# Activation transposes for the output projection moved from the tensor and scalar engines to SP-queue DMA transposes, with the handshake among SP, Pool and PE rewritten

A Trainium2 kernel in raw Bass, reviewed for correctness before it was run.

## The reference

~~~python
import numpy as np
import jax
import jax.numpy as jnp
def _softmax(x, axis=-1):
    return jax.nn.softmax(x, axis=axis)
def _gelu(x):
    return jax.nn.gelu(x, approximate=True)
def _silu(x):
    return jax.nn.silu(x)
def _sigmoid(x):
    return jax.nn.sigmoid(x)
def _layernorm(x, axis=-1, eps=1e-05):
    m = jnp.mean(x, axis=axis, keepdims=True)
    v = jnp.var(x, axis=axis, keepdims=True)
    return (x - m) / jnp.sqrt(v + eps)
def _scatter_add(tgt, idx, src, axis=0):
    return tgt.at[idx].add(src)
def _segment_sum(src, seg, n):
    return jax.ops.segment_sum(src, seg, n)
kernel_name = 'mk_xattn_ffn_d1_seqx_r8_db400c'
def setup_inputs(seed: int=0):
    np.random.seed(seed)
    _w = jnp.asarray
    def _rec_inputs():
        import jax
        import jax.numpy as jnp
        _rk = jax.random.key(seed)
        x = 7.22e-05 + 1 * jax.random.normal(jax.random.fold_in(_rk, 1), (4, 256, 256), jnp.float32)
        _lenS = 256 - jax.random.randint(jax.random.fold_in(_rk, 7), (4,), 0, max(1, 256 // 4) + 1, jnp.int32)
        _lenS2 = 256 - jax.random.randint(jax.random.fold_in(_rk, 8), (4,), 0, max(1, 256 // 4) + 1, jnp.int32)
        _ctx_1024P = jax.random.normal(jax.random.fold_in(_rk, 11), (4, 16, 128), jnp.float32)
        _ctx_1024c = jax.random.dirichlet(jax.random.fold_in(_rk, 511), 0.3 * jnp.ones((16,), jnp.float32), (4, 256))
        _ctx_1024t = jnp.einsum('bsk,bkd->bsd', _ctx_1024c, _ctx_1024P)
        _ctx_1024t = _ctx_1024t * jax.lax.rsqrt(jnp.mean(jnp.square(_ctx_1024t)) + 1e-12) * 0.953939
        ctx_1024 = 2.81802e-05 + 1.00001 * (_ctx_1024t + 0.3 * jax.random.normal(jax.random.fold_in(_rk, 611), (4, 256, 128), jnp.float32))
        return (x, ctx_1024)
    x, ctx_1024 = _rec_inputs()
    def _L0_xattn_setup():
        import jax, jax.numpy as jnp
        import numpy as np
        key = jax.random.key(seed)
        ks = jax.random.split(key, 6)
        B, L, N, C, D = (8, 64, 256, 128, 128)
        return {'teacher_logits': jax.random.normal(ks[0], (B, L, N), dtype=jnp.float32), 'teacher_features': jax.random.normal(ks[1], (B, N, C), dtype=jnp.float32), 'Wq': jax.random.normal(ks[2], (D, C), dtype=jnp.float32) * (1.0 / np.sqrt(C)), 'bq': jnp.zeros((D,), dtype=jnp.float32), 'Wk': jax.random.normal(ks[3], (D, C), dtype=jnp.float32) * (1.0 / np.sqrt(C)), 'bk': jnp.zeros((D,), dtype=jnp.float32)}
    _L0_xattn_all = _L0_xattn_setup()
    _L0_xattn_in = {k: v for k, v in _L0_xattn_all.items() if k in ('Wq', 'bq', 'Wk', 'bk')}
    del _L0_xattn_all
    def _L0_ffn_setup():
        import jax, jax.numpy as jnp
        import numpy as np
        D_MODEL = 256
        HIDDEN = 4 * D_MODEL
        B, S = (2, 512)
        def bit_linear(x, w, b):
            gamma_x = jnp.clip(jnp.max(jnp.abs(x), axis=-1, keepdims=True), 1e-05, None)
            scale_x = 127.0 / gamma_x
            x_dq = jnp.clip(jnp.round(x * scale_x), -128.0, 127.0) / scale_x
            x_ste = x + jax.lax.stop_gradient(x_dq - x)
            gamma_w = jnp.clip(jnp.mean(jnp.abs(w)), 1e-05, None)
            w_dq = jnp.clip(jnp.round(w / gamma_w), -1.0, 1.0) * gamma_w
            w_ste = w + jax.lax.stop_gradient(w_dq - w)
            return jnp.einsum('bsd,hd->bsh', x_ste, w_ste) + b
        key = jax.random.key(seed)
        ks = jax.random.split(key, 7)
        std = 0.02
        return {'x': jax.random.normal(ks[0], (B, S, D_MODEL), dtype=jnp.float32), 'gate_w': jax.random.normal(ks[1], (HIDDEN, D_MODEL), dtype=jnp.float32) * std, 'gate_b': jnp.zeros((HIDDEN,), dtype=jnp.float32), 'val_w': jax.random.normal(ks[2], (HIDDEN, D_MODEL), dtype=jnp.float32) * std, 'val_b': jnp.zeros((HIDDEN,), dtype=jnp.float32), 'out_w': jax.random.normal(ks[3], (D_MODEL, HIDDEN), dtype=jnp.float32) * std, 'out_b': jnp.zeros((D_MODEL,), dtype=jnp.float32)}
    _L0_ffn_all = _L0_ffn_setup()
    _L0_ffn_in = {k: v for k, v in _L0_ffn_all.items() if k in ('gate_w', 'gate_b', 'val_w', 'val_b', 'out_w', 'out_b')}
    del _L0_ffn_all
    return {'x': x, 'ctx_1024': ctx_1024, 'L0_xattn_Wq': _L0_xattn_in['Wq'], 'L0_xattn_bq': _L0_xattn_in['bq'], 'L0_xattn_Wk': _L0_xattn_in['Wk'], 'L0_xattn_bk': _L0_xattn_in['bk'], 'L0_ffn_gate_w': _L0_ffn_in['gate_w'], 'L0_ffn_gate_b': _L0_ffn_in['gate_b'], 'L0_ffn_val_w': _L0_ffn_in['val_w'], 'L0_ffn_val_b': _L0_ffn_in['val_b'], 'L0_ffn_out_w': _L0_ffn_in['out_w'], 'L0_ffn_out_b': _L0_ffn_in['out_b']}
def reference(x, ctx_1024, L0_xattn_Wq, L0_xattn_bq, L0_xattn_Wk, L0_xattn_bk, L0_ffn_gate_w, L0_ffn_gate_b, L0_ffn_val_w, L0_ffn_val_b, L0_ffn_out_w, L0_ffn_out_b):
    import jax
    import jax.numpy as jnp
    def _L0_xattn_ref(teacher_logits, teacher_features, Wq, bq, Wk, bk):
        import jax, jax.numpy as jnp
        import numpy as np
        query = jnp.einsum('bnc,dc->bnd', teacher_features, Wq) + bq
        key = jnp.einsum('bnc,dc->bnd', teacher_features, Wk) + bk
        energy = jnp.einsum('bnd,bmd->bnm', query, key)
        attention = jax.nn.softmax(energy, axis=-1)
        x_m = jnp.einsum('bln,bmn->blm', teacher_logits, attention)
        return x_m
    def _L0_ffn_ref(x, gate_w, gate_b, val_w, val_b, out_w, out_b):
        import jax, jax.numpy as jnp
        import numpy as np
        D_MODEL = 256
        HIDDEN = 4 * D_MODEL
        B, S = (2, 512)
        def bit_linear(x, w, b):
            gamma_x = jnp.clip(jnp.max(jnp.abs(x), axis=-1, keepdims=True), 1e-05, None)
            scale_x = 127.0 / gamma_x
            x_dq = jnp.clip(jnp.round(x * scale_x), -128.0, 127.0) / scale_x
            x_ste = x + jax.lax.stop_gradient(x_dq - x)
            gamma_w = jnp.clip(jnp.mean(jnp.abs(w)), 1e-05, None)
            w_dq = jnp.clip(jnp.round(w / gamma_w), -1.0, 1.0) * gamma_w
            w_ste = w + jax.lax.stop_gradient(w_dq - w)
            return jnp.einsum('bsd,hd->bsh', x_ste, w_ste) + b
        gate = jax.nn.silu(bit_linear(x, gate_w, gate_b))
        val = bit_linear(x, val_w, val_b)
        return bit_linear(gate * val, out_w, out_b)
    x = x + _L0_xattn_ref(_layernorm(x, axis=-1), ctx_1024, L0_xattn_Wq, L0_xattn_bq, L0_xattn_Wk, L0_xattn_bk)
    x = x + _L0_ffn_ref(_layernorm(x, axis=-1), L0_ffn_gate_w, L0_ffn_gate_b, L0_ffn_val_w, L0_ffn_val_b, L0_ffn_out_w, L0_ffn_out_b)
    return x
_drawn_inputs = setup_inputs
def setup_inputs(seed=0):
    import zlib
    import numpy as np
    out = dict(_drawn_inputs(seed))
    spreads = {'L0_xattn_bq': (0.0, 0.1),
     'L0_xattn_bk': (0.0, 2.0),
     'L0_ffn_gate_b': (0.0, 0.8),
     'L0_ffn_val_b': (0.0, 0.8),
     'L0_ffn_out_b': (0.0, 0.339)}
    factors = {'L0_ffn_gate_w': 6.306, 'L0_ffn_val_w': 5.962, 'L0_ffn_out_w': 5.443}
    for name, (base, spread) in spreads.items():
        noise = np.random.default_rng([zlib.crc32(name.encode()), seed]).standard_normal(out[name].shape)
        drawn = base * np.exp(spread * noise) if base else spread * noise
        out[name] = jnp.asarray(drawn.astype(out[name].dtype))
    for name, factor in factors.items():
        out[name] = (out[name] * factor).astype(out[name].dtype)
    return out
~~~

## The kernel before

This version passed the check below.

~~~python
from contextlib import ExitStack
import concourse.bass as bass
from concourse import mybir
ALU = mybir.AluOpType
ACT = mybir.ActivationFunctionType
AX = mybir.AxisListType
F32 = mybir.dt.float32
BF16 = mybir.dt.bfloat16
P = 128
MAGIC = 12582912.0
QMAX = 127.0
LN_EPS = 1e-5
GAMMA_MIN = 1e-5
def xattn_ffn(nc, x_tok, x_T, ctx_T, wqk, bqk, w_gate, w_val, w_out, b_hidden, b_out, out):
    T, D = x_tok.shape[1], x_tok.shape[2]
    B, NK, S = x_T.shape[1], x_T.shape[2], x_T.shape[3]
    DH = wqk.shape[2]
    HID = w_gate.shape[2]
    TB = T // B
    KD = D // P
    KH = HID // P
    HC = HID // 2
    NCH = 2 * HID // HC
    NPART = 3
    KB = NPART * NPART
    WN = KD * HID
    assert D == S == 256 and HC == 512 and NCH == 4 and KH * D == WN
    RING = 3
    WARM = 8
    LAG_T, LAG_O = 2, 3
    ctx = ExitStack()
    with ctx:
        def sb(name, shape, dt=F32):
            return ctx.enter_context(nc.sbuf_tensor(name, shape, dt))
        def sem(name):
            return ctx.enter_context(nc.semaphore(name))
        xt_sb = sb("xt_sb", [P, B, NK, S])
        x_sb = sb("x_sb", [P, T, D])
        ctx_sb = sb("ctx_sb", [P, B * S])
        wqk_sb = sb("wqk_sb", [P, 2, DH])
        bqk_sb = sb("bqk_sb", [P, 2])
        w_sb = [sb(f"w{n}_sb", [P, WN]) for n in ("gate", "val", "out")]
        w_clip = sb("w_clip", [P, WN], BF16)
        w_ter = [sb(f"w{n}_ter", [P, WN], BF16) for n in ("gate", "val", "out")]
        abs_junk = sb("abs_junk", [P, WN], BF16)
        bh_sb = sb("bh_sb", [NCH, HC])
        bh_rest = sb("bh_rest", [NCH, HC])
        bh_part = sb("bh_part", [NCH, NPART, HC], BF16)
        bias_rows = sb("bias_rows", [P, HC], BF16)
        bo_sb = sb("bo_sb", [P, D])
        ident = sb("ident", [P, P])
        ident16 = sb("ident16", [P, P], BF16)
        ones = sb("ones", [P, P])
        magic = sb("magic", [P, 1])
        qT = sb("qT", [P, B * S])
        kT = sb("kT", [P, B * S])
        prob = sb("prob", [P, B, TB, S])
        attT = sb("attT", [P, B, NK, S])
        nmax = sb("nmax", [P, B, TB])
        psumr = sb("psumr", [P, B, TB])
        prec = sb("prec", [P, B, TB])
        st1 = sb("st1", [P, T, 6])
        mv1 = sb("mv1", [P, T, 2])
        ve1 = sb("ve1", [P, T])
        rstd1 = sb("rstd1", [P, T])
        nm1 = sb("nm1", [P, T])
        nmr1 = sb("nmr1", [P, T])
        mhalf = sb("mhalf", [P, T])
        xc = sb("xc", [P, T, D])
        x2 = sb("x2", [P, T, D])
        x2b = sb("x2b", [P, T, D])
        st2 = sb("st2", [P, T, 6])
        mv2 = sb("mv2", [P, T, 2])
        ve2 = sb("ve2", [P, T])
        nm2 = sb("nm2", [P, T])
        rstd2 = sb("rstd2", [P, T])
        h = sb("h", [P, T, D])
        hq = sb("hq", [P, T, D], BF16)
        hmax = sb("hmax", [P, T])
        gam = sb("gam", [P, T])
        rgam = sb("rgam", [P, T])
        qs = sb("qs", [P, T])
        s_gv = sb("s_gv", [P, T, 2])
        r_gv = sb("r_gv", [P, T, NCH])
        r_rest = sb("r_rest", [P, T, NCH, NPART])
        r_cols = sb("r_cols", [P, T, P], BF16)
        hT = sb("hT", [P, T, KD + 1, P], BF16)
        asum = sb("asum", [P, 3])
        gw = sb("gw", [P, 3])
        rgw = sb("rgw", [P, 3])
        wdq = sb("wdq", [P, 3])
        wdi = sb("wdi", [P, NCH])
        warm = sb("warm", [P, HC], BF16)
        sil = sb("sil", [P, RING, HID])
        prod = sb("prod", [P, RING, HID])
        pq = sb("pq", [P, RING, HID], BF16)
        pT = sb("pT", [P, RING, HID], BF16)
        pmax = sb("pmax", [P, T])
        pgam = sb("pgam", [P, T])
        prg = sb("prg", [P, T])
        pqs = sb("pqs", [P, T])
        s_o = sb("s_o", [P, T])
        res = sb("res", [P, T, D])
        psG = ctx.enter_context(nc.psum_tensor("psG", [P, HID], F32))
        psV = ctx.enter_context(nc.psum_tensor("psV", [P, HID], F32))
        psT = ctx.enter_context(nc.psum_tensor("psT", [P, 2, HID], BF16))
        psO = ctx.enter_context(nc.psum_tensor("psO", [P, 2 * D], F32))
        psH = ctx.enter_context(nc.psum_tensor("psH", [P, 2 * D], F32))
        halves = [psG[:, 0:HC], psG[:, HC:HID], psV[:, 0:HC], psV[:, HC:HID]]
        ps_att = [psO[:], halves[3], psO[:], halves[3]]
        ps_y = [halves[0], halves[1], halves[2], psO[:]]
        ps_e = [psT[:, i, :].bitcast(F32) for i in range(2)]
        ps_hT = [psH[:, 192 * i:192 * (i + 1)].bitcast(BF16) for i in range(2)]
        ps_ws = psH[:, 400:403]
        l_wqk = sem("l_wqk")
        l_ctx = [sem(f"l_ctx{i}") for i in range(2)]
        l_w = [sem(f"l_w{n}") for n in ("gate", "val", "out")]
        l_x = [sem(f"l_x{i}") for i in range(2)]
        l_xt = [sem(f"l_xt{i}") for i in range(2)]
        l_bh, l_bo, l_rows = sem("l_bh"), sem("l_bo"), sem("l_rows")
        stored = sem("stored")
        cz, c_id, c_ones, c_magic, c_half = sem("cz"), sem("c_id"), sem("c_ones"), sem("c_magic"), sem("c_half")
        c_rows0, c_rcols, c_warm = sem("c_rows0"), sem("c_rcols"), sem("c_warm")
        bh_step = sem("bh_step")
        proj_done, proj_out = sem("proj_done"), sem("proj_out")
        e_done, max_done, exp_done, prec_done, norm_done = (sem(n) for n in (
            "e_done", "max_done", "exp_done", "prec_done", "norm_done"))
        attT_ps, attT_out, y_done, x2_done = (sem(n) for n in ("attT_ps", "attT_out", "y_done", "x2_done"))
        st1_done, mv1_done, rstd1_step, xc_done = (sem(n) for n in (
            "st1_done", "mv1_done", "rstd1_step", "xc_done"))
        st2_done, mv2_done, rstd2_step, h_done, hmax_done = (sem(n) for n in (
            "st2_done", "mv2_done", "rstd2_step", "h_done", "hmax_done"))
        gam_done, rgam_done, scales_done, hq_step, hq_done = (sem(n) for n in (
            "gam_done", "rgam_done", "scales_done", "hq_step", "hq_done"))
        qs_done = sem("qs_done")
        r_step, r_gv_done, x2b_done = sem("r_step"), sem("r_gv_done"), sem("x2b_done")
        hT_ps, hT_out = sem("hT_ps"), sem("hT_out")
        abs_done, wsum_done, gw_step, gw_done = (sem(n) for n in ("abs_done", "wsum_done", "gw_step", "gw_done"))
        round_done, clip_done, ter_done = sem("round_done"), sem("clip_done"), sem("ter_done")
        gate_done, val_done, sil_done, prod_done = (sem(n) for n in (
            "gate_done", "val_done", "sil_done", "prod_done"))
        pmax_done, pgam_step, pqs_done, pround_done, pq_done = (sem(n) for n in (
            "pmax_done", "pgam_step", "pqs_done", "pround_done", "pq_done"))
        pT_ps, pT_out, o_done, so_done, res_done = (sem(n) for n in (
            "pT_ps", "pT_out", "o_done", "so_done", "res_done"))
        out_t = out.rearrange("(t p) d -> p t d", p=P)
        block = ctx.enter_context(nc.Block())
        @block.sync
        def _(sp):
            hb = B // 2
            sp.dma_start(wqk_sb[:], wqk).then_inc(l_wqk, 16)
            sp.dma_start(ctx_sb[:, 0:hb * S], ctx_T[:, 0:hb * S]).then_inc(l_ctx[0], 16)
            sp.dma_start(bqk_sb[:], bqk).then_inc(l_wqk, 16)
            sp.dma_start(ctx_sb[:, hb * S:], ctx_T[:, hb * S:]).then_inc(l_ctx[1], 16)
            sp.dma_start(x_sb[:, 0:T // 2, :], x_tok[:, 0:T // 2, :]).then_inc(l_x[0], 16)
            sp.dma_start(x_sb[:, T // 2:, :], x_tok[:, T // 2:, :]).then_inc(l_x[1], 16)
            sp.dma_start(w_sb[0][:], w_gate.rearrange("p k h -> p (k h)")).then_inc(l_w[0], 16)
            sp.dma_start(xt_sb[:, 0:hb], x_T[:, 0:hb]).then_inc(l_xt[0], 16)
            sp.dma_start(bh_sb[:], b_hidden).then_inc(l_bh, 16)
            sp.dma_start(w_sb[1][:], w_val.rearrange("p k h -> p (k h)")).then_inc(l_w[1], 16)
            sp.dma_start(xt_sb[:, hb:], x_T[:, hb:]).then_inc(l_xt[1], 16)
            sp.dma_start(w_sb[2][:], w_out.rearrange("p k d -> p (k d)")).then_inc(l_w[2], 16)
            sp.dma_start(bo_sb[:], b_out.partition_broadcast(P)).then_inc(l_bo, 16)
            sp.wait_ge(bh_step, 5)
            sp.wait_ge(c_rows0, 1)
            for r in range(KB):
                sp.dma_start(bias_rows[r:r + 97:32, :], bh_part[:, r % NPART, :]).then_inc(l_rows, 16)
            for t in range(T):
                sp.wait_ge(res_done, t + 1)
                sp.dma_start(out_t[:, t, :], res[:, t, :]).then_inc(stored, 16)
            sp.wait_ge(stored, 16 * T)
        @block.gpsimd
        def _(pool):
            nc.gpsimd.memset(ident[:], 0.0).then_inc(cz, 1)
            nc.gpsimd.memset(mhalf[:], -0.5).then_inc(c_half, 1)
            pool.wait_ge(cz, 1)
            nc.gpsimd.affine_select(out=ident[:], in_=ident[:], compare_op=ALU.not_equal, fill=1.0, base=0,
                                    pattern=[[-1, P]], channel_multiplier=1).then_inc(c_id, 1)
            pool.wait_ge(c_id, 1)
            nc.gpsimd.tensor_copy(ident16[:], ident[:]).then_inc(c_id, 1)
            nc.gpsimd.memset(bias_rows[:], 0.0).then_inc(c_rows0, 1)
            nc.gpsimd.memset(r_cols[:], 0.0).then_inc(c_rcols, 1)
            def same(dst, src):
                return nc.gpsimd.tensor_scalar(dst, src, 1.0, 0.0, ALU.mult, ALU.add)
            def bias_parts():
                pool.wait_ge(l_bh, 16)
                same(bh_part[:, 0, :], bh_sb[:]).then_inc(bh_step, 1)
                pool.wait_ge(bh_step, 1)
                nc.gpsimd.tensor_tensor(bh_rest[:], bh_sb[:], bh_part[:, 0, :], ALU.subtract).then_inc(bh_step, 1)
                pool.wait_ge(bh_step, 2)
                same(bh_part[:, 1, :], bh_rest[:]).then_inc(bh_step, 1)
                pool.wait_ge(bh_step, 3)
                nc.gpsimd.tensor_tensor(bh_sb[:], bh_rest[:], bh_part[:, 1, :], ALU.subtract).then_inc(bh_step, 1)
                pool.wait_ge(bh_step, 4)
                same(bh_part[:, 2, :], bh_sb[:]).then_inc(bh_step, 1)
            def ln1(g):
                a, b = g * T // 2, (g + 1) * T // 2
                pool.wait_ge(mv1_done, b)
                nc.gpsimd.tensor_scalar(ve1[:, a:b], mv1[:, a:b, 1], LN_EPS, 1.0, ALU.add,
                                        ALU.mult).then_inc(rstd1_step, 1)
                nc.gpsimd.tensor_scalar(nm1[:, a:b], mv1[:, a:b, 0], -1.0, 0.0, ALU.mult,
                                        ALU.add).then_inc(rstd1_step, 1)
                pool.wait_ge(rstd1_step, 4 * g + 2)
                nc.gpsimd.tensor_tensor(rstd1[:, a:b], ve1[:, a:b], mhalf[:, a:b],
                                        ALU.pow).then_inc(rstd1_step, 1)
                pool.wait_ge(rstd1_step, 4 * g + 3)
                nc.gpsimd.tensor_tensor(nmr1[:, a:b], nm1[:, a:b], rstd1[:, a:b],
                                        ALU.mult).then_inc(rstd1_step, 1)
            def normalise(b):
                pool.wait_ge(prec_done, b + 1)
                for m in range(TB):
                    nc.gpsimd.tensor_scalar(prob[:, b, m, :], prob[:, b, m, :], prec[:, b, m:m + 1], 1.0,
                                            ALU.mult, ALU.mult).then_inc(norm_done, 1)
            def ln2(b):
                a, e = b * TB, (b + 1) * TB
                pool.wait_ge(mv2_done, e)
                nc.gpsimd.tensor_scalar(ve2[:, a:e], mv2[:, a:e, 1], LN_EPS, 1.0, ALU.add,
                                        ALU.mult).then_inc(rstd2_step, 1)
                nc.gpsimd.tensor_scalar(nm2[:, a:e], mv2[:, a:e, 0], -1.0, 0.0, ALU.mult,
                                        ALU.add).then_inc(rstd2_step, 1)
                pool.wait_ge(rstd2_step, 3 * b + 2)
                nc.gpsimd.tensor_tensor(rstd2[:, a:e], ve2[:, a:e], mhalf[:, a:e],
                                        ALU.pow).then_inc(rstd2_step, 1)
                pool.wait_ge(rstd2_step, 3 * b + 3)
                for t in range(a, e):
                    nc.gpsimd.tensor_scalar(h[:, t, :], x2[:, t, :], nm2[:, t:t + 1], rstd2[:, t:t + 1],
                                            ALU.add, ALU.mult).then_inc(h_done, 1)
            def quant(b):
                a, e = b * TB, (b + 1) * TB
                for t in range(a, e):
                    pool.wait_ge(hq_step, t + 1)
                    nc.gpsimd.tensor_scalar(hq[:, t, :], h[:, t, :], -MAGIC, 1.0, ALU.add,
                                            ALU.mult).then_inc(hq_done, 1)
                pool.wait_ge(r_gv_done, b + 1)
                cols = r_cols[:, a:e, :].rearrange("p t (q c) -> p t q c", c=32)
                whole = r_gv[:, a:e, :].unsqueeze(3).to_broadcast([P, TB, NCH, NPART])
                rest = r_rest[:, a:e]
                part = [cols[:, :, :, NPART * i:NPART * (i + 1)] for i in range(NPART)]
                same(part[0], whole).then_inc(r_step, 1)
                pool.wait_ge(r_step, 5 * b + 1)
                nc.gpsimd.tensor_tensor(rest, whole, part[0], ALU.subtract).then_inc(r_step, 1)
                pool.wait_ge(r_step, 5 * b + 2)
                same(part[1], rest).then_inc(r_step, 1)
                pool.wait_ge(r_step, 5 * b + 3)
                nc.gpsimd.tensor_tensor(rest, rest, part[1], ALU.subtract).then_inc(r_step, 1)
                pool.wait_ge(r_step, 5 * b + 4)
                same(part[2], rest).then_inc(r_step, 1)
            ln1(0)
            normalise(0)
            ln1(1)
            normalise(1)
            normalise(2)
            bias_parts()
            normalise(3)
            pool.wait_ge(c_rcols, 1)
            for b in range(B):
                ln2(b)
                quant(b)
            pool.wait_ge(l_bo, 16)
            for t in range(T):
                nc.gpsimd.tensor_tensor(x2b[:, t, :], x2[:, t, :], bo_sb[:], ALU.add).then_inc(x2b_done, 1)
                pool.wait_ge(pround_done, t + 1)
                if t >= RING:
                    pool.wait_ge(pT_ps, t - RING + 1)
                nc.gpsimd.tensor_scalar(pq[:, t % RING, :], prod[:, t % RING, :], -MAGIC, 1.0, ALU.add,
                                        ALU.mult).then_inc(pq_done, 1)
        @block.vector
        def _(dve):
            nc.vector.memset(warm[:], 1.0).then_inc(c_warm, 1)
            nc.vector.memset(ones[:], 1.0).then_inc(c_ones, 1)
            nc.vector.memset(magic[:], MAGIC).then_inc(c_magic, 1)
            def stats1(g):
                dve.wait_ge(l_x[g], 16)
                a, b = g * T // 2, (g + 1) * T // 2
                for t in range(a, b):
                    nc.vector.bn_stats(st1[:, t, :], x_sb[:, t, :]).then_inc(st1_done, 1)
                for t in range(a, b):
                    dve.wait_ge(st1_done, t + 1)
                    nc.vector.bn_aggr(mv1[:, t, :], st1[:, t, :]).then_inc(mv1_done, 1)
            def row_max(b):
                dve.wait_ge(e_done, b + 1)
                nc.vector.tensor_reduce(nmax[:, b, :], ps_e[b % 2].rearrange("p (m n) -> p m n", m=TB),
                                        AX.X, ALU.max, negate=True).then_inc(max_done, 1)
            def invert_sum(b):
                dve.wait_ge(exp_done, TB * (b + 1))
                nc.vector.reciprocal(prec[:, b, :], psumr[:, b, :]).then_inc(prec_done, 1)
            def add_x(b):
                dve.wait_ge(y_done, b + 1)
                for i in range(TB):
                    t = b * TB + i
                    dve.wait_ge(xc_done, t + 1)
                    nc.vector.scalar_tensor_tensor(x2[:, t, :], ps_y[b][:, i * D:(i + 1) * D],
                                                   rstd1[:, t:t + 1], xc[:, t, :], ALU.mult,
                                                   ALU.add).then_inc(x2_done, 1)
                for t in range(b * TB, (b + 1) * TB):
                    dve.wait_ge(x2_done, t + 1)
                    nc.vector.bn_stats(st2[:, t, :], x2[:, t, :]).then_inc(st2_done, 1)
                for t in range(b * TB, (b + 1) * TB):
                    dve.wait_ge(st2_done, t + 1)
                    nc.vector.bn_aggr(mv2[:, t, :], st2[:, t, :]).then_inc(mv2_done, 1)
            def scales_a(b):
                a, e = b * TB, (b + 1) * TB
                dve.wait_ge(h_done, e)
                nc.vector.tensor_reduce(hmax[:, a:e], h[:, a:e, :], AX.X, ALU.max,
                                        apply_absolute_value=True).then_inc(hmax_done, 1)
                dve.wait_ge(hmax_done, b + 1)
                nc.vector.tensor_scalar(gam[:, a:e], hmax[:, a:e], GAMMA_MIN, None, ALU.max).then_inc(gam_done, 1)
                dve.wait_ge(gam_done, b + 1)
                nc.vector.reciprocal(rgam[:, a:e], gam[:, a:e]).then_inc(rgam_done, 1)
                dve.wait_ge(rgam_done, b + 1)
                nc.vector.tensor_scalar(qs[:, a:e], rgam[:, a:e], QMAX, None, ALU.mult).then_inc(qs_done, 1)
                dve.wait_ge(qs_done, b + 1)
                for t in range(a, e):
                    nc.vector.tensor_scalar(h[:, t, :], h[:, t, :], qs[:, t:t + 1], MAGIC, ALU.mult,
                                            ALU.add).then_inc(hq_step, 1)
            def scales_b(b):
                a, e = b * TB, (b + 1) * TB
                dve.wait_ge(gw_done, 2)
                nc.vector.tensor_tensor(r_gv[:, a:e, :], rgam[:, a:e].unsqueeze(2).to_broadcast([P, TB, NCH]),
                                        wdi[:].unsqueeze(1).to_broadcast([P, TB, NCH]),
                                        ALU.mult).then_inc(r_gv_done, 1)
                nc.vector.tensor_tensor(s_gv[:, a:e, :], gam[:, a:e].unsqueeze(2).to_broadcast([P, TB, 2]),
                                        wdq[:, 0:2].unsqueeze(1).to_broadcast([P, TB, 2]),
                                        ALU.mult).then_inc(scales_done, 1)
            def weight_scale(w):
                dve.wait_ge(wsum_done, w + 1)
                nc.vector.tensor_scalar(gw[:, w:w + 1], ps_ws[:, w:w + 1], 1.0 / (P * WN), GAMMA_MIN,
                                        ALU.mult, ALU.max).then_inc(gw_step, 1)
                dve.wait_ge(gw_step, 2 * w + 1)
                nc.vector.reciprocal(rgw[:, w:w + 1], gw[:, w:w + 1]).then_inc(gw_step, 1)
                nc.vector.tensor_scalar(wdq[:, w:w + 1], gw[:, w:w + 1], 1.0 / QMAX, None, ALU.mult)
                dve.wait_ge(gw_step, 2 * w + 2)
                if w < 2:
                    nc.vector.tensor_scalar(wdi[:, 2 * w:2 * w + 2], rgw[:, w:w + 1].to_broadcast([P, 2]), QMAX,
                                            None, ALU.mult).then_inc(gw_done, 1)
            def ternary(w):
                dve.wait_ge(round_done, w + 1)
                if w:
                    dve.wait_ge(ter_done, w)
                nc.vector.tensor_scalar(w_clip[:], w_sb[w][:], MAGIC, 1.0, ALU.subtract,
                                        ALU.min).then_inc(clip_done, 1)
                dve.wait_ge(clip_done, w + 1)
                nc.vector.tensor_scalar(w_ter[w][:], w_clip[:], -1.0, None, ALU.max).then_inc(ter_done, 1)
            stats1(0)
            row_max(0)
            row_max(1)
            stats1(1)
            invert_sum(0)
            row_max(2)
            invert_sum(1)
            row_max(3)
            weight_scale(0)
            invert_sum(2)
            ternary(0)
            add_x(0)
            invert_sum(3)
            scales_a(0)
            add_x(1)
            weight_scale(1)
            scales_b(0)
            ternary(1)
            add_x(2)
            scales_a(1)
            scales_b(1)
            add_x(3)
            weight_scale(2)
            scales_a(2)
            scales_b(2)
            scales_a(3)
            scales_b(3)
            ternary(2)
            def finish(t):
                dve.wait_ge(o_done, t + 1)
                dve.wait_ge(x2b_done, t + 1)
                dve.wait_ge(so_done, t + 1)
                nc.vector.scalar_tensor_tensor(res[:, t, :], psO[:, (t % 2) * D:(t % 2 + 1) * D],
                                               s_o[:, t:t + 1], x2b[:, t, :], ALU.mult,
                                               ALU.add).then_inc(res_done, 1)
            for t in range(T + LAG_O):
                if t < T:
                    r = t % RING
                    dve.wait_ge(sil_done, t + 1)
                    dve.wait_ge(val_done, t + 1)
                    if t >= RING:
                        dve.wait_ge(pq_done, t - RING + 1)
                    nc.vector.tensor_tensor(prod[:, r, :], psV[:], sil[:, r, :],
                                            ALU.mult).then_inc(prod_done, 1)
                    dve.wait_ge(prod_done, t + 1)
                    nc.vector.tensor_reduce(pmax[:, t:t + 1], prod[:, r, :], AX.X, ALU.max,
                                            apply_absolute_value=True).then_inc(pmax_done, 1)
                    dve.wait_ge(pmax_done, t + 1)
                    nc.vector.tensor_scalar(pgam[:, t:t + 1], pmax[:, t:t + 1], s_gv[:, t, 1:2], GAMMA_MIN,
                                            ALU.mult, ALU.max).then_inc(pgam_step, 1)
                    dve.wait_ge(pgam_step, 2 * t + 1)
                    nc.vector.reciprocal(prg[:, t:t + 1], pgam[:, t:t + 1]).then_inc(pgam_step, 1)
                    nc.vector.tensor_scalar(s_o[:, t:t + 1], pgam[:, t:t + 1], wdq[:, 2:3], None,
                                            ALU.mult).then_inc(so_done, 1)
                    dve.wait_ge(pgam_step, 2 * t + 2)
                    nc.vector.tensor_scalar(pqs[:, t:t + 1], prg[:, t:t + 1], s_gv[:, t, 1:2], QMAX,
                                            ALU.mult, ALU.mult).then_inc(pqs_done, 1)
                if t >= LAG_O:
                    finish(t - LAG_O)
        @block.scalar
        def _(act):
            def project_out(i):
                act.wait_ge(proj_done, i + 1)
                dst = (qT, kT)[i % 2]
                nc.scalar.activation(dst[:, (i // 2) * HC:(i // 2 + 1) * HC], halves[i], ACT.Identity,
                                     bias=bqk_sb[:, i % 2:i % 2 + 1]).then_inc(proj_out, 1)
            def exps(b):
                act.wait_ge(max_done, b + 1)
                for m in range(TB):
                    nc.scalar.activation(prob[:, b, m, :], ps_e[b % 2][:, m * S:(m + 1) * S], ACT.Exp,
                                         bias=nmax[:, b, m:m + 1],
                                         accum_out=psumr[:, b, m:m + 1]).then_inc(exp_done, 1)
            def abs_sum(w):
                act.wait_ge(l_w[w], 16)
                if w:
                    act.wait_ge(abs_done, w)
                nc.scalar.activation(abs_junk[:], w_sb[w][:], ACT.Abs,
                                     accum_out=asum[:, w:w + 1]).then_inc(abs_done, 1)
            def add_magic(w):
                act.wait_ge(gw_step, 2 * w + 2)
                act.wait_ge(c_magic, 1)
                nc.scalar.activation(w_sb[w][:], w_sb[w][:], ACT.Identity, bias=magic[:],
                                     scale=rgw[:, w:w + 1]).then_inc(round_done, 1)
            def attT_copy(b):
                act.wait_ge(attT_ps, b + 1)
                nc.scalar.copy(attT[:, b].rearrange("p k m -> p (k m)"), ps_att[b]).then_inc(attT_out, 1)
            def centre(g):
                act.wait_ge(rstd1_step, 4 * g + 4)
                for t in range(g * T // 2, (g + 1) * T // 2):
                    nc.scalar.activation(xc[:, t, :], x_sb[:, t, :], ACT.Identity,
                                         bias=nmr1[:, t:t + 1]).then_inc(xc_done, 1)
            act.wait_ge(l_wqk, 32)
            for i in range(4):
                project_out(i)
            exps(0)
            exps(1)
            centre(0)
            exps(2)
            attT_copy(0)
            abs_sum(0)
            exps(3)
            attT_copy(1)
            attT_copy(2)
            add_magic(0)
            attT_copy(3)
            centre(1)
            abs_sum(1)
            add_magic(1)
            def hT_copy(t):
                act.wait_ge(hT_ps, t + 1)
                nc.scalar.copy(hT[:, t].rearrange("p k m -> p (k m)"), ps_hT[t % 2]).then_inc(hT_out, 1)
            hT_copy(0)
            hT_copy(1)
            abs_sum(2)
            add_magic(2)
            for t in range(T + LAG_T):
                if t < T:
                    r = t % RING
                    act.wait_ge(gate_done, t + 1)
                    if t >= RING:
                        act.wait_ge(prod_done, t - RING + 1)
                    nc.scalar.activation(sil[:, r, :], psG[:], ACT.Silu,
                                         scale=s_gv[:, t, 0:1]).then_inc(sil_done, 1)
                if 1 <= t <= T:
                    u = t - 1
                    act.wait_ge(pqs_done, u + 1)
                    nc.scalar.activation(prod[:, u % RING, :], prod[:, u % RING, :], ACT.Identity,
                                         bias=magic[:], scale=pqs[:, u:u + 1]).then_inc(pround_done, 1)
                if t + 2 < T:
                    hT_copy(t + 2)
                if t >= LAG_T:
                    u = t - LAG_T
                    act.wait_ge(pT_ps, u + 1)
                    if u >= RING:
                        act.wait_ge(o_done, u - RING + 1)
                    nc.scalar.copy(pT[:, u % RING, :], psT[:, u % 2, :]).then_inc(pT_out, 1)
        @block.tensor
        def _(pe):
            pe.wait_ge(c_warm, 1)
            for _ in range(WARM):
                nc.tensor.matmul(ps_e[0], warm[:, 0:P], warm[:], start=True, stop=True)
            def project(i):
                pe.wait_ge(l_ctx[i // 2], 16)
                nc.tensor.matmul(halves[i], wqk_sb[:, i % 2, :], ctx_sb[:, (i // 2) * HC:(i // 2 + 1) * HC],
                                 start=True, stop=True).then_inc(proj_done, 1)
            def energy(b):
                pe.wait_ge(proj_out, 2 * (b // 2) + 2)
                if b >= 2:
                    pe.wait_ge(exp_done, TB * (b - 1))
                for m in range(TB):
                    mm = nc.tensor.matmul(ps_e[b % 2][:, m * S:(m + 1) * S],
                                          qT[:, b * S + m * P:b * S + (m + 1) * P], kT[:, b * S:(b + 1) * S],
                                          start=True, stop=True)
                mm.then_inc(e_done, 1)
            def att_transpose(b):
                pe.wait_ge(c_id, 2)
                if b >= 2:
                    pe.wait_ge(attT_out, b - 1)
                elif b == 1:
                    pe.wait_ge(proj_out, 4)
                pe.wait_ge(norm_done, TB * (b + 1))
                for k in range(NK):
                    for m in range(TB):
                        mm = nc.tensor.transpose(ps_att[b][:, k * S + m * P:k * S + (m + 1) * P],
                                                 prob[:, b, m, k * P:(k + 1) * P], ident[:])
                mm.then_inc(attT_ps, 1)
            def apply_att(b):
                pe.wait_ge(attT_out, b + 1)
                pe.wait_ge(l_xt[b // 2], 16)
                for i in range(TB):
                    for k in range(NK):
                        mm = nc.tensor.matmul(ps_y[b][:, i * D:(i + 1) * D],
                                              xt_sb[:, b, k, i * P:(i + 1) * P], attT[:, b, k, :],
                                              start=(k == 0), stop=(k == NK - 1))
                mm.then_inc(y_done, 1)
            def weight_sum(w):
                pe.wait_ge(c_ones, 1)
                pe.wait_ge(abs_done, w + 1)
                if w:
                    pe.wait_ge(gw_step, 2 * w - 1)
                nc.tensor.matmul(ps_ws[:, w:w + 1], ones[:], asum[:, w:w + 1], start=True,
                                 stop=True).then_inc(wsum_done, 1)
            def h_transpose(t):
                pe.wait_ge(hq_done, t + 1)
                pe.wait_ge(r_step, 5 * (t // TB + 1))
                if t:
                    pe.wait_ge(hT_out, t)
                for k in range(KD):
                    nc.tensor.transpose(ps_hT[t % 2][:, k * P:(k + 1) * P], hq[:, t, k * P:(k + 1) * P],
                                        ident16[:])
                nc.tensor.transpose(ps_hT[t % 2][:, KD * P:(KD + 1) * P], r_cols[:, t, :],
                                    ident16[:]).then_inc(hT_ps, 1)
            pe.wait_ge(l_wqk, 32)
            project(0)
            project(1)
            project(2)
            energy(0)
            project(3)
            energy(1)
            energy(2)
            att_transpose(0)
            energy(3)
            att_transpose(1)
            apply_att(0)
            weight_sum(0)
            att_transpose(2)
            apply_att(1)
            att_transpose(3)
            apply_att(2)
            apply_att(3)
            weight_sum(1)
            pe.wait_ge(gw_step, 3)
            h_transpose(0)
            h_transpose(1)
            def hidden(t, ps, w, done):
                for c in range(2):
                    g = 2 * w + c
                    nc.tensor.matmul(ps[:, c * HC:(c + 1) * HC], hT[32 * g:32 * g + KB, t, KD, :],
                                     bias_rows[32 * g:32 * g + KB, :], start=True, stop=False,
                                     tile_position=(32 * g, 0))
                for k in range(KD):
                    for c in range(2):
                        mm = nc.tensor.matmul(ps[:, c * HC:(c + 1) * HC], hT[:, t, k, :],
                                              w_ter[w][:, k * HID + c * HC:k * HID + (c + 1) * HC],
                                              start=False, stop=(k == KD - 1))
                mm.then_inc(done, 1)
            for t in range(T + LAG_O):
                if t < T:
                    pe.wait_ge(hT_out, t + 1)
                    if t == 0:
                        pe.wait_ge(l_rows, 16 * KB)
                        pe.wait_ge(x2_done, T)
                        pe.wait_ge(ter_done, 1)
                    else:
                        pe.wait_ge(sil_done, t)
                    hidden(t, psG, 0, gate_done)
                    if t == 0:
                        pe.wait_ge(ter_done, 2)
                    else:
                        pe.wait_ge(prod_done, t)
                    hidden(t, psV, 1, val_done)
                if t == 0:
                    pe.wait_ge(hT_out, 2)
                    weight_sum(2)
                    pe.wait_ge(gw_step, 5)
                if t + 2 < T:
                    h_transpose(t + 2)
                if LAG_T <= t < T + LAG_T:
                    u = t - LAG_T
                    pe.wait_ge(pq_done, u + 1)
                    if u >= 2:
                        pe.wait_ge(pT_out, u - 1)
                    for k in range(KH):
                        mm = nc.tensor.transpose(psT[:, u % 2, k * P:(k + 1) * P],
                                                 pq[:, u % RING, k * P:(k + 1) * P], ident16[:])
                    mm.then_inc(pT_ps, 1)
                if t >= LAG_O:
                    u = t - LAG_O
                    pe.wait_ge(pT_out, u + 1)
                    if u == 0:
                        pe.wait_ge(ter_done, 3)
                    if u:
                        pe.wait_ge(res_done, u)
                    for k in range(KH):
                        mm = nc.tensor.matmul(psO[:, (u % 2) * D:(u % 2 + 1) * D],
                                              pT[:, u % RING, k * P:(k + 1) * P],
                                              w_ter[2][:, k * D:(k + 1) * D], start=(k == 0),
                                              stop=(k == KH - 1))
                    mm.then_inc(o_done, 1)
def kernel(x, ctx_1024, L0_xattn_Wq, L0_xattn_bq, L0_xattn_Wk, L0_xattn_bk, L0_ffn_gate_w, L0_ffn_gate_b,
           L0_ffn_val_w, L0_ffn_val_b, L0_ffn_out_w, L0_ffn_out_b):
    import numpy as np
    import concourse.bacc as bacc
    from concourse import mybir as mb
    from concourse.bass_utils import run_bass_kernel_spmd
    x, c = np.asarray(x), np.asarray(ctx_1024)
    B, S, D = x.shape
    C = c.shape[2]
    def rows_to_partitions(a):
        return a.reshape(-1, 128, a.shape[-1]).transpose(1, 0, 2)
    laid = {
        "x_tok": rows_to_partitions(x.reshape(B * S, D)),
        "x_T": x.transpose(2, 0, 1).reshape(D // 128, 128, B, S).transpose(1, 2, 0, 3),
        "ctx_T": c.transpose(2, 0, 1).reshape(C, B * S),
        "wqk": np.stack([np.asarray(L0_xattn_Wq).T, np.asarray(L0_xattn_Wk).T], axis=1),
        "bqk": np.stack([np.asarray(L0_xattn_bq), np.asarray(L0_xattn_bk)], axis=1),
        "w_gate": rows_to_partitions(np.asarray(L0_ffn_gate_w).T),
        "w_val": rows_to_partitions(np.asarray(L0_ffn_val_w).T),
        "w_out": rows_to_partitions(np.asarray(L0_ffn_out_w).T),
        "b_hidden": np.concatenate([np.asarray(L0_ffn_gate_b), np.asarray(L0_ffn_val_b)]).reshape(4, -1),
        "b_out": np.asarray(L0_ffn_out_b),
    }
    nc = bacc.Bacc("TRN2", target_bir_lowering=False, num_devices=1)
    arrays, args = {}, []
    for name, a in laid.items():
        arrays[f"in_{name}"] = np.ascontiguousarray(a)
        args.append(nc.dram_tensor(f"in_{name}", a.shape, mb.dt.from_np(a.dtype), kind="ExternalInput").ap())
    out = nc.dram_tensor("out_x", (B * S, D), mb.dt.from_np(x.dtype), kind="ExternalOutput").ap()
    xattn_ffn(nc, *args, out)
    r = run_bass_kernel_spmd(nc, [arrays], core_ids=[0])
    return r.results[0]["out_x"].reshape(B, S, D)
~~~

## The change

The quantised hidden activations `pq` must be transposed into `pT` before the output projection. Earlier this cost eight PE transposes into PSUM and one ScalarE copy per token tile. Now SP issues one DMA transpose per tile straight from SBUF to SBUF, which takes that work off PE and ScalarE in the main loop. The three-slot rings stay; `pT_out` now counts 16 per tile, Pool and PE wait on multiples of 16, and the output stores trail the transposes by two tiles.

~~~diff
--- before.py
+++ after.py
@@ -164,11 +164,17 @@
             sp.wait_ge(bh_step, 5)
             sp.wait_ge(c_rows0, 1)
             for r in range(KB):
                 sp.dma_start(bias_rows[r:r + 97:32, :], bh_part[:, r % NPART, :]).then_inc(l_rows, 16)
-            for t in range(T):
-                sp.wait_ge(res_done, t + 1)
-                sp.dma_start(out_t[:, t, :], res[:, t, :]).then_inc(stored, 16)
+            for t in range(T + 2):
+                if t < T:
+                    sp.wait_ge(pq_done, t + 1)
+                    if t >= RING:
+                        sp.wait_ge(o_done, t - RING + 1)
+                    sp.dma_start_transpose(pT[:, t % RING, :].rearrange("p (k m) -> p k m", m=P), pq[:, t % RING, :]).then_inc(pT_out, 16)
+                if t >= 2:
+                    sp.wait_ge(res_done, t - 1)
+                    sp.dma_start(out_t[:, t - 2, :], res[:, t - 2, :]).then_inc(stored, 16)
             sp.wait_ge(stored, 16 * T)
         @block.gpsimd
         def _(pool):
             nc.gpsimd.memset(ident[:], 0.0).then_inc(cz, 1)
@@ -260,9 +266,9 @@
             for t in range(T):
                 nc.gpsimd.tensor_tensor(x2b[:, t, :], x2[:, t, :], bo_sb[:], ALU.add).then_inc(x2b_done, 1)
                 pool.wait_ge(pround_done, t + 1)
                 if t >= RING:
-                    pool.wait_ge(pT_ps, t - RING + 1)
+                    pool.wait_ge(pT_out, 16*(t - RING + 1))
                 nc.gpsimd.tensor_scalar(pq[:, t % RING, :], prod[:, t % RING, :], -MAGIC, 1.0, ALU.add,
                                         ALU.mult).then_inc(pq_done, 1)
         @block.vector
         def _(dve):
@@ -470,14 +476,8 @@
                     nc.scalar.activation(prod[:, u % RING, :], prod[:, u % RING, :], ACT.Identity,
                                          bias=magic[:], scale=pqs[:, u:u + 1]).then_inc(pround_done, 1)
                 if t + 2 < T:
                     hT_copy(t + 2)
-                if t >= LAG_T:
-                    u = t - LAG_T
-                    act.wait_ge(pT_ps, u + 1)
-                    if u >= RING:
-                        act.wait_ge(o_done, u - RING + 1)
-                    nc.scalar.copy(pT[:, u % RING, :], psT[:, u % 2, :]).then_inc(pT_out, 1)
         @block.tensor
         def _(pe):
             pe.wait_ge(c_warm, 1)
             for _ in range(WARM):
@@ -587,20 +587,11 @@
                     weight_sum(2)
                     pe.wait_ge(gw_step, 5)
                 if t + 2 < T:
                     h_transpose(t + 2)
-                if LAG_T <= t < T + LAG_T:
-                    u = t - LAG_T
-                    pe.wait_ge(pq_done, u + 1)
-                    if u >= 2:
-                        pe.wait_ge(pT_out, u - 1)
-                    for k in range(KH):
-                        mm = nc.tensor.transpose(psT[:, u % 2, k * P:(k + 1) * P],
-                                                 pq[:, u % RING, k * P:(k + 1) * P], ident16[:])
-                    mm.then_inc(pT_ps, 1)
                 if t >= LAG_O:
                     u = t - LAG_O
-                    pe.wait_ge(pT_out, u + 1)
+                    pe.wait_ge(pT_out, 16 * (u + 1))
                     if u == 0:
                         pe.wait_ge(ter_done, 3)
                     if u:
                         pe.wait_ge(res_done, u)
~~~

## The check

The check is the build for the chip, then a run in the instruction-level simulator with its race detector on. The run must end, and the outputs must be finite and agree with the reference within bounds. The ways it can end:

A. it passes
B. a data race: two accesses to the same memory (SBUF, PSUM or DRAM) that nothing orders, a PSUM bank conflict among them
C. a semaphore race: a wait that different increments can meet, or an increment or clear that is not ordered with a wait and can change what the wait sees
D. deadlock or hang: instructions wait on each other for ever, whether the build finds the cycle, the simulator stops, or the run times out
E. NaN or inf turns up in an output or on the way
F. wrong values: finite, but they differ from the reference by more than the check allows
G. a read of memory that was never written or still holds another tile's data, or an access out of bounds
H. the build refuses the kernel: no space, an operand or instruction that the hardware rules do not allow, or a check of the builder such as low-precision accumulation
I. the chip stops the program with an error

## The review, before the run

**Sizes.** T = 8, RING = 3, KH = 8, LAG_O = 3.

**Semaphore `pT_out`.** It was incremented by 1 by ScalarE, in order. It is now incremented by 16 by each of eight DMAs issued from SP.
- PE waits at a partial count for every tile but the last: `pe.wait_ge(pT_out, 16 * (u + 1))`.
- Pool does the same with `pool.wait_ge(pT_out, 16*(t - RING + 1))`.

Such a count names a particular DMA only if the next DMA cannot start until the previous one has landed. SP's waits before transpose t are `pq_done >= t + 1` and, from t = 3, `o_done >= t - 2`.
- Transposes 0, 1 and 2 need only `pq_done` 1, 2 and 3. Pool produces `pq` 0, 1 and 2 without any wait on `pT_out`.
- SP first waits on `res_done` after transpose 2 has been issued. Nothing puts the completion of transpose 0 before the issue of transpose 1 or 2.
- In steady state, transpose t waits at most for transpose t-3, through Pool's wait and through `o_done`. At least three may be in flight.

PE's wait for 16 can therefore be met by, say, ten increments of transpose 0 and six of transpose 1. PE would then read `pT` slot 0 with part of it unwritten. Pool's wait for 16 before it overwrites `pq` slot 0 is equally ambiguous.

Sharing the SP queue does not repair this. The Trainium skill's "DMA: Bandwidth & Descriptors" says that completion is not FIFO per issuing engine, that each participating SDMA engine adds its own increment, and that each in-flight slot needs its own semaphore.

The old code avoided this pattern. `l_ctx`, `l_x` and `l_xt` are split per transfer. `l_wqk`, `l_rows` and `stored` are awaited only at their totals of 32, 144 and 128. The repair is one semaphore per ring slot.

**Ring `pT`.** The DMA writes slot t % 3 after `o_done >= t - 2`, so the matmul on tile t-3 has finished reading. Safe against that read.

**Ring `pq`.** Pool writes, the DMA reads after `pq_done`, and reuse waits on `pT_out`. This is sound only if that count is.

**Ring `prod`.** DVE still waits on `pq_done` before reuse. Safe.

**PSUM.** `psT` is now used only through `ps_e`, early on. `psO` halves keep `res_done` and `o_done`, and `x2_done >= T` still precedes the first output matmul. No new bank overlap.

**Deadlock.**
- SP trip 2 stops on `res_done >= 1`, that is `finish(0)` in DVE trip 3.
- That needs `o_done` 1, which needs transpose 0, issued in SP trip 0.
- Transpose 3 follows that store, and PE wants it only in trip 6.
- Later trips repeat this spacing. The tail t = 8, 9 stores tiles 6 and 7, and `stored` reaches 128. No cycle.

**Removed waits.** ScalarE no longer waits on `pT_ps`. `sil` is still guarded by `prod_done`, and `hT` has a separate slot per tile. `pT_ps` is left without users, which is harmless.

**Operands.** Source and destination are bf16. 128 partitions is a multiple of 16, the destination is SBUF, and the issuer is HWDGE. The 3-D view `p k m` should give `pT[p, k, m] = pq[m, k*128 + p]`, the layout the removed transposes produced. Whether the builder accepts this three-dimensional SBUF-to-SBUF form is not shown by any earlier line. If it orders blocks otherwise, values would be wrong.

**Concurrent transposes.** All come from one SP stream, and the stores beside them are ordinary DMAs. Safe.

**Numerics.** The data are integers up to 127 in magnitude, exact in bf16. Unchanged.

The least trustworthy place is the shared `pT_out` with partial waits while several transposes are outstanding. Next is the builder's acceptance of the transpose operands. It passes only if the checker treats DMAs on one queue as completing in order.

Chances: A 20%, B 7%, C 52%, D 2%, E 1%, F 4%, G 1%, H 12%, I 1%.

Forecast: C

## The result

The version failed with a semaphore race.

~~~text
SemaphoreRace: PE (I-911) waits for semaphore $171 pT_out >= 16, which can be met by SP (I-77) (incremented it to 16) and also by SP (I-79) (incremented it to 32): on hardware the wait may pass after either.
~~~

## The repair

A later version passed the same check. Against the failing version:

~~~diff
--- before.py
+++ after.py
@@ -141,8 +141,9 @@
             "gate_done", "val_done", "sil_done", "prod_done"))
         pmax_done, pgam_step, pqs_done, pround_done, pq_done = (sem(n) for n in (
             "pmax_done", "pgam_step", "pqs_done", "pround_done", "pq_done"))
-        pT_ps, pT_out, o_done, so_done, res_done = (sem(n) for n in (
-            "pT_ps", "pT_out", "o_done", "so_done", "res_done"))
+        pT_ps, o_done, so_done, res_done = (sem(n) for n in (
+            "pT_ps", "o_done", "so_done", "res_done"))
+        pT_out = [sem(f"pT_out{t}") for t in range(T)]
         out_t = out.rearrange("(t p) d -> p t d", p=P)
         block = ctx.enter_context(nc.Block())
         @block.sync
@@ -170,7 +171,7 @@
                     sp.wait_ge(pq_done, t + 1)
                     if t >= RING:
                         sp.wait_ge(o_done, t - RING + 1)
-                    sp.dma_start_transpose(pT[:, t % RING, :].rearrange("p (k m) -> p k m", m=P), pq[:, t % RING, :]).then_inc(pT_out, 16)
+                    sp.dma_start_transpose(pT[:, t % RING, :].rearrange("p (k m) -> p k m", m=P), pq[:, t % RING, :]).then_inc(pT_out[t], 16)
                 if t >= 2:
                     sp.wait_ge(res_done, t - 1)
                     sp.dma_start(out_t[:, t - 2, :], res[:, t - 2, :]).then_inc(stored, 16)
@@ -267,7 +268,7 @@
                 nc.gpsimd.tensor_tensor(x2b[:, t, :], x2[:, t, :], bo_sb[:], ALU.add).then_inc(x2b_done, 1)
                 pool.wait_ge(pround_done, t + 1)
                 if t >= RING:
-                    pool.wait_ge(pT_out, 16*(t - RING + 1))
+                    pool.wait_ge(pT_out[t - RING], 16)
                 nc.gpsimd.tensor_scalar(pq[:, t % RING, :], prod[:, t % RING, :], -MAGIC, 1.0, ALU.add,
                                         ALU.mult).then_inc(pq_done, 1)
         @block.vector
@@ -590,7 +591,7 @@
                     h_transpose(t + 2)
                 if t >= LAG_O:
                     u = t - LAG_O
-                    pe.wait_ge(pT_out, 16 * (u + 1))
+                    pe.wait_ge(pT_out[u], 16)
                     if u == 0:
                         pe.wait_ge(ter_done, 3)
                     if u:
~~~

## Why

The fault is one DMA semaphore shared by all eight transposes and awaited at partial counts. SP issues each transpose with `.then_inc(pT_out, 16)`. PE waits for tile u with `pe.wait_ge(pT_out, 16 * (u + 1))`, and Pool waits with `pool.wait_ge(pT_out, 16*(t - RING + 1))`. Each wait is meant to name one particular transfer.

A partial count can do that only if a later transfer cannot add to the semaphore before the earlier one has landed. The waits in front of transpose t do not provide this.

- `sp.wait_ge(pq_done, t + 1)` says that Pool has written the source. For tiles 0, 1 and 2, Pool writes `pq` without any wait on `pT_out`.
- `sp.wait_ge(o_done, t - RING + 1)` applies only from t = 3.
- The first wait on `res_done` comes in SP trip 2, after transpose 2 has been issued.

Transposes 0, 1 and 2 can therefore all be outstanding together.

The only PE wait for the value 16 has u = 0, in PE trip 3 (`t >= LAG_O`). Transpose 3 cannot have been issued by then: it follows the store of tile 0, which needs `res_done`, then `o_done`, then this very wait. The sixteen increments can thus come from any mix of transposes 0, 1 and 2.

The tool saw SP I-77 bring the count to 16 and SP I-79 bring it to 32. It says that on hardware the wait may pass after either. If it passes on the second transfer's increments, or on a mix, `pT` slot 0 need not be complete.

By the same count, PE's wait for tile u can be met by any mix of transposes 0 to u + 2, as far as these exist. Only u = 7 is unambiguous, because 128 is the total. Pool's wait in trip t can be met by any mix of transposes 0 to t-1. The message names only PE's first wait; the others follow from the code.

The version before the change did not have this problem. There `pT_out` was raised by 1 by ScalarE copies, one engine working in order.

The repair makes `pT_out` a list: `pT_out = [sem(f"pT_out{t}") for t in range(T)]`. The transpose raises `pT_out[t]`, Pool waits `pool.wait_ge(pT_out[t - RING], 16)`, and PE waits `pe.wait_ge(pT_out[u], 16)`. Each semaphore now receives sixteen in total from one DMA, so 16 means that this transfer has wholly landed.

That is a cure and not a silencing: both consumers now wait for the transfer whose bytes they depend on. All four places are needed. Taking `pT_out` out of the old tuple is only part of the new declaration, and `pT_ps` stays as an unused name. SP's ring wait on `o_done`, the store loop and the transpose operands are untouched.

The later version passed with the same transpose operands, so neither the builder nor the layout of the three-dimensional view was a fault. One semaphore per ring slot should also do, since transpose u + 3 waits for `o_done >= u + 1`, hence for PE's wait on tile u; not run. The evidence does not show whether any value actually came out wrong in the failing version, or whether the checker would also have reported Pool's waits.

## On a chip

Yes, it can do harm: PE could read a `pT` slot that is not fully written, or Pool could overwrite a `pq` slot that a transpose is still reading. The Trainium skill's "DMA: Bandwidth & Descriptors" says that completion is not FIFO per issuing engine, and reports stale partitions on trn2 when two DMAs in flight shared a semaphore. How often the spacing of these tiles would let it happen has not been measured.

## The review in hindsight

The review was right in cause and letter. The step that decided it was to list the waits in front of each transpose and find that "Nothing puts the completion of transpose 0 before the issue of transpose 1 or 2." It then applied this to PE's wait for 16, which is the wait that the tool named.

Its comparison with `l_wqk`, `l_rows` and `stored`, which are awaited only at their totals, showed why those shared semaphores are safe and `pT_out` is not.

Its proposed repair, one semaphore per ring slot, differs from the one that ran, which has one per tile. By the ring waits the smaller form should hold too, but it was not run. The doubt about the three-dimensional transpose operand was fair on what was visible; the later passing version closed it.

## What to carry to other kernels

When a producer moves from a compute engine to DMA, multiplying the old counts by 16 does not by itself carry the handshake over, because DMAs from one queue need not complete in order. For every wait below a DMA semaphore's total, list which transfers can have been issued by then. If more than one can supply the missing increments, give each in-flight transfer or ring slot its own semaphore, or wait for the total. Then make the list again for a slot's semaphore, because the slot's next transfer raises it too.
